# A change to a kernel

A Trainium2 kernel in raw Bass. Each change is traced through the code before it is run; then its result is given, and at the end why.

## The inputs

From the reference program:

~~~python
kernel_name = 'mk_audio_tower_d2_tok_audfeat512_r4_de65a2'
~~~

The reference program's inputs, by name, type and shape:

~~~text
x: float32 [32, 256, 7]
L0_tok_W: float32 [128, 4680]
L0_tok_b: float32 [128]
L0_attn_Wq: float32 [128, 128]
L0_attn_bq: float32 [128]
L0_attn_Wk: float32 [128, 128]
L0_attn_bk: float32 [128]
L0_ffn_Wr: float32 [128, 8]
L0_ffn_br: float32 [8]
L0_ffn_W1: float32 [8, 128, 512]
L0_ffn_b1: float32 [8, 512]
L0_ffn_W2: float32 [8, 512, 128]
L0_ffn_b2: float32 [8, 128]
L1_attn_Wq: float32 [128, 128]
L1_attn_bq: float32 [128]
L1_attn_Wk: float32 [128, 128]
L1_attn_bk: float32 [128]
L1_attn_Wv: float32 [128, 128]
L1_attn_bv: float32 [128]
L1_attn_Wo: float32 [128, 128]
L1_attn_bo: float32 [128]
L1_attn_rel_k: float32 [137, 16]
L1_attn_rel_v: float32 [137, 16]
L1_ffn_gate_w: float32 [64, 128]
L1_ffn_w1: float32 [64, 128, 64]
L1_ffn_w3: float32 [64, 128, 64]
L1_ffn_w2: float32 [64, 64, 128]
L1_ffn_sw1: float32 [128, 128]
L1_ffn_sw3: float32 [128, 128]
L1_ffn_sw2: float32 [128, 128]
~~~

## The kernel

This version passes the check below. Parts that the changes do not touch are left out, as marked.

~~~python
import concourse.bass as bass
from concourse import mybir
from contextlib import ExitStack
import numpy as np
FP32 = mybir.dt.float32
FP32R = mybir.dt.float32r
BF16 = mybir.dt.bfloat16
U32 = mybir.dt.uint32
ALU = mybir.AluOpType
ACT = mybir.ActivationFunctionType
AX = mybir.AxisListType
P = 128
B, T, CIN, D = 32, 256, 7, 128
L = T - 1
ROWS = (P, L - P)
C = CIN + 1
NT = 2 * B
EPS = 1e-5
G = 4
class Bench:
# ... lines 21 to 30 left out
    def sb(self, name, shape, dt=FP32):
        return self.stack.enter_context(self.nc.sbuf_tensor(f"{self.stage}_{name}", shape, dt))
    def ps(self, name, shape, dt=FP32):
        return self.stack.enter_context(self.nc.psum_tensor(f"{self.stage}_{name}", shape, dt))
    def sem(self, name):
        self.sems.append(self.nc.alloc_semaphore(f"{self.stage}_{name}"))
        return self.sems[-1]
class Ahead:
    def __init__(self, bench, tensors):
        self.loaded, self.tensors = bench.sem("loaded"), tensors
        self.sb = {name: bench.sb(name, shape) for name, (shape, _) in tensors.items()}
    def start(self, nc):
        with nc.Block() as block:
            @block.sync
            def _(sp):
                for name, (_, src) in self.tensors.items():
                    sp.dma_start(self.sb[name][:], src).then_inc(self.loaded, 16)
    def wait(self, eng):
        eng.wait_ge(self.loaded, 16 * len(self.tensors))
class Chain:
    def __init__(self, eng, sem, base=0):
        self.eng, self.sem, self.n = eng, sem, base
    def __call__(self, instruction):
        instruction.then_inc(self.sem, 1)
        self.n = self.n + 1
        self.eng.wait_ge(self.sem, self.n)
def outer(nc_eng, out, left, right, n, a, c):
    return nc_eng.tensor_tensor(
        out,
        left.unsqueeze(3).to_broadcast([P, n, a, c]),
        right.unsqueeze(2).to_broadcast([P, n, a, c]),
        ALU.mult)
THREE = ((0, 0), (0, 1), (1, 0))
def rest(engine, out, value, rounded):
    return engine.tensor_tensor(out, value, rounded.bitcast(FP32), ALU.subtract)
class Steps:
    def __init__(self, n, unroll):
        self.passes, self.unroll = n // unroll, unroll
    def run(self, engine, step, ahead):
        for n in range(-ahead, self.unroll):
            step(n // self.unroll, n % self.unroll)
        with engine.Fori(1, self.passes - 1) as i:
            for j in range(self.unroll):
                step(i, j)
        for j in range(self.unroll):
            step(self.passes - 1, j)
    def later(self, i, j, k):
        i, j = i + (j + k) // self.unroll, (j + k) % self.unroll
# ... lines 79 to 89 stand in the diff
        dt_sb = m.sb("dt", [P, 2])
# ... lines 91 to 99 stand in the diff
        r2v = m.sb("r2v", [P, 2, C ** 3])
        q2v = m.sb("q2v", [P, 2, C ** 3])
        r2v_p = [m.sb(f"r2v_{k}", [P, 2, C ** 3], FP32R) for k in "hl"]
        feat = [m.sb(f"feat_{k}", [P, 2, NA, P], FP32R) for k in "hl"]
        feat_low = m.sb("feat_low", [P, 2, 2, P], FP32R)
        w = m.sb("w", [P, NA + 2, C * D])
        w_p = [m.sb(f"w_{k}", [P, NA, C * D], FP32R) for k in "hl"]
        w_low_h, w_low_p = (m.sb(f"w_low_{k}", [P, 2, C * D], FP32R) for k in "hp")
        after_r = m.sb("after_r", [P, T], FP32R)
        bias = m.sb("bias", [P, D])
        a3 = w[:, 2, :].rearrange("p (s f) -> p s f", s=2)
        prod = w[:, 0:2, :].rearrange("p s (c o) -> p s c o", c=C)
        inc = m.sb("inc", [P, 2, D])
        a3_ps = m.ps("a3_ps", [P, 2, NA, P])
        low_ps = m.ps("low_ps", [P, 2, 2, P])
        small_ps = m.ps("small_ps", [P, 512])
        main_ps = [m.ps(f"main_ps{s}", [P, C * D]) for s in range(2)]
        e1_ps = main_ps[0]
        h_ps = small_ps[:, 0:2 * D].rearrange("p (s d) -> p s d", s=2)
        e2_ps = small_ps[:, 2 * D:2 * D + 2 * C * C]
        x_in, w_in, zeroed = m.sem("x_in"), m.sem("w_in"), m.sem("zeroed")
        vec, v_ready, e1_ready = m.sem("vec"), m.sem("v_ready"), m.sem("e1_ready")
        pre_ready, vq_ready, q2_pre_ready = m.sem("pre_ready"), m.sem("vq_ready"), m.sem("q2_pre_ready")
        e2_ready, low_ready, q2_ready = m.sem("e2_ready"), m.sem("low_ready"), m.sem("q2_ready")
        r2v_ready, q2v_ready = m.sem("r2v_ready"), m.sem("q2v_ready")
        r2v_round, r2v_rest = m.sem("r2v_round"), m.sem("r2v_rest")
        acc_ready, sum_ready = m.sem("acc_ready"), m.sem("sum_ready")
        w_round, w_rest = m.sem("w_round"), m.sem("w_rest")
        a3_ready, feat_round, feat_rest = m.sem("a3_ready"), m.sem("feat_round"), m.sem("feat_rest")
        main_ready, prod_ready, inc_ready = m.sem("main_ready"), m.sem("prod_ready"), m.sem("inc_ready")
        h_ready, h_done = m.sem("h_ready"), m.sem("h_done")
# ... lines 131 to 145 stand in the diff
            @block.vector
# ... lines 147 to 156 stand in the diff
                        v[0:n, :, s, 1:C],
                        x1[0:n, s, :].rearrange("p (b c) -> p b c", c=CIN),
                        x0[0:n, s, :].rearrange("p (b c) -> p b c", c=CIN), ALU.subtract)
# ... lines 160 to 196 stand in the diff
                    nc.vector.tensor_tensor(a3[:, s, :], a3_ps[:, s].rearrange("p j c -> p (j c)"), q2v[:, s, :],
                                            ALU.add).then_inc(sum_ready, 1)
                def combine(b, s, first=False):
                    dve.wait_ge(main_ready, 2 * b + s + 1)
                    if not first:
                        dve.wait_ge(inc_ready, 2 * b + s - 1)
                    nc.vector.tensor_tensor(
                        prod[:, s], main_ps[s][:].rearrange("p (c o) -> p c o", c=C),
                        vt[:, bass.ds(2 * b + s, 1), :].rearrange("p n c -> p (n c)").unsqueeze(2)
                        .to_broadcast([P, C, D]), ALU.mult).then_inc(prod_ready, 1)
                    dve.wait_ge(prod_ready, 2 * b + s + 1)
                    if s == 0 and not first:
                        dve.wait_ge(h_ready, b)
                    nc.vector.tensor_reduce(inc[:, s, :], prod[:, s].rearrange("p c o -> p o c"),
                                            AX.X, ALU.add).then_inc(inc_ready, 1)
                def finish(b):
                    dve.wait_ge(h_ready, b + 1)
                    nc.vector.tensor_tensor(h[:, bass.ds(2 * b, 2), :], h_ps,
                                            bias[:].unsqueeze(1).to_broadcast([P, 2, D]),
                                            ALU.add).then_inc(h_done, 1)
                    dve.wait_ge(h_done, b + 1)
                    for s in range(2):
                        nc.vector.bn_stats(stats[:, bass.ds(2 * b + s, 1), :].rearrange("p n k -> p (n k)"),
                                           h[:, bass.ds(2 * b + s, 1), :].rearrange("p n k -> p (n k)"))
                def feat_remainder(b, s):
                    dve.wait_ge(feat_round, 2 * b + s + 1)
# ... lines 223 to 237 stand in the diff
                features(1)
                feat_remainder(0, 1)
                total(1, 0)
                combine(0, 0, first=True)
                total(1, 1)
                feat_remainder(1, 0)
                features(2)
                combine(0, 1, first=True)
                feat_remainder(1, 1)
                total(2, 0)
                combine(1, 0)
                total(2, 1)
# ... lines 250 to 256 stand in the diff
                    combine(b, 0)
                    total(b + 1, 1)
# ... lines 259 to 264 stand in the diff
                combine(B - 2, 0)
                total(B - 1, 1)
                finish(B - 3)
                feat_remainder(B - 1, 0)
                combine(B - 2, 1)
                feat_remainder(B - 1, 1)
                combine(B - 1, 0)
                finish(B - 2)
                combine(B - 1, 1)
                finish(B - 1)
            @block.gpsimd
            def _(pool):
                vt = tile_view(v)
                def outer_q2(b, first=False):
                    pool.wait_ge(q2_ready, b + 1)
                    if not first:
                        pool.wait_ge(sum_ready, 2 * b)
                    outer(nc.gpsimd, q2v[:].rearrange("p n (a c) -> p n a c", c=C), q2[:],
                          vt[:, bass.ds(2 * b, 2), :], 2, C * C, C).then_inc(q2v_ready, 1)
# ... lines 284 to 296 stand in the diff
                    act.wait_ge(r2v_ready, b + 1)
                    nc.scalar.activation(r2v_p[0][:], r2v[:], ACT.Copy).then_inc(r2v_round, 1)
                def evacuate(b, s, first=False):
                    act.wait_ge(a3_ready, 2 * b + s + 1)
                    if not first:
                        act.wait_ge(main_ready, 2 * b - 1 + s)
                        act.wait_ge(feat_rest, 2 * b + s)
# ... lines 304 to 310 stand in the diff
                act.wait_ge(feat_rest, 1)
                evacuate(0, 1, first=True)
                rounded(1)
                evacuate(1, 0)
                rounded(2)
                evacuate(1, 1)
                with nc.scalar.Fori(1, B - 2) as b:
                    evacuate(b + 1, 0)
                    rounded(b + 2)
# ... lines 320 to 337 stand in the diff
                    if not first:
                        pe.wait_ge(feat_rest, 2 * b - 1 + s)
                    to = a3_ps[:, s].rearrange("p j c -> p (j c)")
                    for k in range(2):
                        if s == 1:
                            nc.tensor.matmul(to, after_r[:, P:T], r2v_p[k][:, 0, :], start=(k == 0), stop=False)
                        last = nc.tensor.matmul(to, after_r[:, 0:P], r2v_p[k][:, s, :],
# ... lines 345 to 358 left out
                def main(b, s, half, first=False):
# ... lines 360 to 364 left out
                    for j in range(NA):
                        for fk, wk in THREE:
                            nc.tensor.matmul(main_ps[s][:, cols], feat[fk][:, s, j, :], w_p[wk][:, j, cols],
# ... lines 368 to 373 left out
                def running_sum(b, first=False, ahead=3):
                    pe.wait_ge(q2_ready, b + ahead)
                    pe.wait_ge(inc_ready, 2 * b + 2)
                    if not first:
                        pe.wait_ge(h_done, b)
                    nc.tensor.matmul(h_ps[:, 0, :], upto[:, 0:P], inc[:, 0, :], start=True, stop=True)
                    nc.tensor.matmul(h_ps[:, 1, :], upto[:, P:T], inc[:, 0, :], start=True, stop=False)
# ... lines 381 to 386 stand in the diff
                nc.tensor.matmul(e1[:, :, 1, :], after[:, P:T], v[:, :, 0, :], start=False, stop=False,
# ... lines 388 to 394 stand in the diff
                turn(0, 0, first=True)
                turn(0, 1)
                pe.wait_ge(w_rest, 1)
                level2(1, first=True)
# ... lines 399 to 443 left out
def norm_factors(nc, stats, mean, rstd, stage):
    with Bench(nc, stage) as m:
        spread = m.sb("spread", [P, NT])
        var = m.sb("var", [P, NT])
        vec, var_ready, std_ready = m.sem("vec"), m.sem("var_ready"), m.sem("std_ready")
# ... lines 449 to 451 left out
            def _(dve):
                link = Chain(dve, vec)
                link(nc.vector.tensor_tensor(mean[:], mean_e, mean_o, ALU.add))
                link(nc.vector.tensor_scalar(mean[:], mean[:], 0.5, None, ALU.mult))
                link(nc.vector.tensor_tensor(spread[:], mean_e, mean_o, ALU.subtract))
                link(nc.vector.scalar_tensor_tensor(spread[:], spread[:], 0.25, spread[:],
                                                    ALU.mult, ALU.mult))
                link(nc.vector.tensor_tensor(var[:], m2_e, m2_o, ALU.add))
                link(nc.vector.scalar_tensor_tensor(var[:], var[:], 1.0 / D, spread[:],
                                                    ALU.mult, ALU.add))
                nc.vector.tensor_scalar(var[:], var[:], EPS, None, ALU.add).then_inc(var_ready, 1)
                dve.wait_ge(std_ready, 1)
                nc.vector.reciprocal(rstd[:], var[:])
            @block.scalar
            def _(act):
                act.wait_ge(var_ready, 1)
                nc.scalar.activation(var[:], var[:], ACT.Sqrt).then_inc(std_ready, 1)
# ... lines 469 to 477 left out
def fuzzy_attention(nc, K, h, mean, rstd, stats, wq, bq, wk, bk, behind):
    ident = K["ident"]
    INV = 1.0 / 0.3
    U = 8
    steps = Steps(B, U)
    later, old = steps.later, steps.old
    with Bench(nc, "fuz") as m:
        def ring(name, shape, n=2):
# ... lines 486 to 491 left out
        neg_max, total, inv, rise_by, fall_by = (ring(n, [P, 2]) for n in (
# ... lines 493 to 496 left out
        w_in = m.sem("w_in")
        (x_ready, turned, xT_ready, qk_done, qk_ready, score_done, max_ready, e_ready, inv_ready, by_ready,
         fall_ready, f_ready, fT_done, fT_ready, out_done, h_ready) = (m.sem(n) for n in (
# ... lines 500 to 505 left out
        with nc.Block() as block:
            @block.sync
            def _(sp):
                for dst, src in ((wq_sb, wq), (wk_sb, wk), (bq_sb, bq), (bk_sb, bk)):
                    sp.dma_start(dst[:], src).then_inc(w_in, 16)
                behind(sp)
                sp.wait_ge(w_in, 64)
            @block.vector
            def _(dve):
# ... lines 515 to 527 left out
                def factors(i, j):
# ... lines 529 to 533 left out
                    nc.vector.reciprocal(inv[r][:], total[r][:]).then_inc(inv_ready, 1)
# ... lines 535 to 565 left out
            def _(act):
# ... lines 567 to 577 left out
                def read_turned(i, j):
# ... lines 579 to 582 left out
                    nc.scalar.activation(xT[j % 2][:], turn_ps[:, 0, :], ACT.Copy).then_inc(xT_ready, 1)
# ... lines 584 to 600 left out
                def read_fT(i, j):
# ... lines 602 to 605 left out
                    nc.scalar.activation(fT[r][:], fT_ps[r][:], ACT.Copy).then_inc(fT_ready, 1)
# ... lines 607 to 676 left out
def clear_slots(x_slots, results, zeros, cleared, eng):
    per, again = zeros.shape[1] // D, 4
    n = per * again
    for r in range(0, SLOTS, P * n):
        eng.dma_start(x_slots[r:r + P * n, :].rearrange("(p k n) d -> p k (n d)", p=P, k=again),
                      zeros[:].unsqueeze(1).to_broadcast([P, again, per * D])).then_inc(cleared, 16)
    for y_slots, rows in results:
        eng.dma_start(y_slots[rows:rows + 1, :], zeros[0:1, 0:D]).then_inc(cleared, 16)
def router_logits(nc, K, h, mean, rstd, logits, gate, gate_bias, n_exp, stage):
    ident = K["ident"]
    with Bench(nc, stage) as m:
# ... lines 688 to 693 left out
        w_in, x_ready, turned, xT_ready, logit_done, read = (m.sem(n) for n in (
# ... lines 695 to 698 left out
        with nc.Block() as block:
            @block.sync
            def _(sp):
                sp.dma_start(gate_sb[:], gate).then_inc(w_in, 16)
                if gate_bias is not None:
                    sp.dma_start(bias[:], gate_bias.partition_broadcast(P)).then_inc(w_in, 16)
                sp.wait_ge(w_in, 16 * loads)
# ... lines 706 to 732 left out
            def _(act):
                def step(i, j):
                    g = 2 * i + j
                    act.wait_ge(turned, g + 1)
                    if old(i, j, 2):
                        act.wait_ge(logit_done, g - 1)
                    nc.scalar.activation(xT[j][:], turn_ps[j][:], ACT.Copy).then_inc(xT_ready, 1)
                steps.run(nc.scalar, step, 0)
# ... lines 741 to 766 left out
def route_top1(nc, K, logits, scatter_at, gather_at, tile_expert):
    wide = [P, NT, E0]
    with Bench(nc, "route0") as m:
        best, first, slot = m.sb("best", [P, NT]), m.sb("first", [P, NT]), m.sb("slot", [P, NT])
        work, onehot = m.sb("work", wide), m.sb("onehot", wide)
        onehot_b = m.sb("onehot_b", wide, BF16)
        total = m.sb("total", wide)
# ... lines 774 to 780 left out
        vec, onehot_ready, counted = m.sem("vec"), m.sem("onehot_ready"), m.sem("counted")
        with nc.Block() as block:
            @block.vector
            def _(dve):
# ... lines 785 to 811 left out
                upto, k, flip2 = n_tiles, 1, 0
                while k < E0:
# ... lines 814 to 816 left out
                    upto, flip2, k = nxt, 1 - flip2, 2 * k
# ... lines 818 to 831 left out
            def _(pe):
                pe.wait_ge(onehot_ready, 1)
                nc.tensor.matmul(within_ps[:], K["after_b"][:], onehot_b[:], start=True, stop=True)
                nc.tensor.matmul(total_ps[:], K["ones_b"][:], onehot_b[:], start=True, stop=True)\
                    .then_inc(counted, 1)
def scatter_rows(nc, h, mean, rstd, x_slots, scatter_at, n_to, stage):
    with Bench(nc, stage) as m:
# ... lines 839 to 841 left out
        x_ready, tick_ready = m.sem("x_ready"), m.sem("tick_ready")
        sent = [m.sem(f"sent{j}") for j in range(G)]
        with nc.Block() as block:
            @block.vector
            def _(dve):
                def rows(i, first=False):
                    for j in range(G):
                        if not first:
                            dve.wait_ge(sent[j], 16 * n_to * i)
                        nc.vector.tensor_copy(at[j][:].unsqueeze(2), scatter_at[:, 0:n_to, bass.ds(i * G + j, 1)])
                        normalise(nc, x[j][:], h, mean, rstd, i * G + j).then_inc(x_ready, 1)
                rows(0, first=True)
                with nc.vector.Fori(1, NT // G) as i:
                    rows(i)
            @block.gpsimd
            def _(pool):
                nc.gpsimd.memset(tick[:], 0.0).then_inc(tick_ready, 1)
                pool.wait_ge(tick_ready, 1)
                with nc.gpsimd.Fori(0, NT // G) as i:
                    for j in range(G):
                        pool.wait_ge(tick_ready, i * G + j + 1)
                        pool.wait_ge(x_ready, i * G + j + 1)
                        nc.gpsimd.tensor_tensor(tick[:, 1:2], tick[:, 0:1], tick[:, 0:1], ALU.mult)\
                            .then_inc(tick_ready, 1)
                        for k in range(n_to):
                            nc.gpsimd.indirect_dma_start(
                                x_slots[:], bass.IndirectOffsetOnAxis(ap=at[j][:, k:k + 1], axis=0),
                                x[j][:], None).then_inc(sent[j], 16)
                for j in range(G):
                    pool.wait_ge(sent[j], 16 * n_to * (NT // G))
def gather_rows(nc, h, stats, y_slots, gather_at, weight, n_from, stage):
    with Bench(nc, stage) as m:
# ... lines 874 to 876 left out
        at_ready, h_ready, tick_ready = m.sem("at_ready"), m.sem("h_ready"), m.sem("tick_ready")
        got = [m.sem(f"got{j}") for j in range(2 * G)]
# ... lines 879 to 907 left out
            def _(pool):
                nc.gpsimd.memset(tick[:], 0.0).then_inc(tick_ready, 1)
                pool.wait_ge(tick_ready, 1)
                with nc.gpsimd.Fori(0, NT // W) as i:
                    for j in range(W):
                        pool.wait_ge(tick_ready, i * W + j + 1)
                        pool.wait_ge(at_ready, i * W + j + 1)
                        nc.gpsimd.tensor_tensor(tick[:, 1:2], tick[:, 0:1], tick[:, 0:1], ALU.mult)\
                            .then_inc(tick_ready, 1)
                        for k in range(n_from):
                            nc.gpsimd.indirect_dma_start(
                                y[j][:, k, :], None, y_slots[:],
                                bass.IndirectOffsetOnAxis(ap=at[j][:, k:k + 1], axis=0)).then_inc(got[j], 16)
def experts_top1(nc, K, x_slots, y_slots, tile_expert, loaded):
    ident = K["ident"]
    HC = HID0 // P
    WIDE = HID0 + HC
    with Bench(nc, "exp0") as m:
# ... lines 926 to 935 left out
        x_in = [m.sem(f"x_in{j}") for j in range(4)]
        y_out = [m.sem(f"y_out{j}") for j in range(4)]
        turned, xT_ready, w1_ready, w2_ready, hid_done, hid_a, hid_v, y_done, y_ready = (m.sem(n) for n in (
# ... lines 939 to 941 left out
        with nc.Block() as block:
            @block.sync
            def _(sp):
                def load(n, j):
                    sp.dma_start(x[j][:], x_slots[bass.ds(n * P, P), :]).then_inc(x_in[j], 16)
                def step(i, j):
# ... lines 948 to 952 left out
                    sp.dma_start(y_slots[bass.ds(n * P, P), :], y[j][:]).then_inc(y_out[j], 16)
# ... lines 954 to 958 left out
                loaded.wait(sp)
            def hidden(eng, relu, i, j, k, ready):
                n = 4 * i + j
                eng.wait_ge(hid_done, n + 1)
                eng.wait_ge(w1_ready, n + 1)
                if old(i, j, 2):
                    eng.wait_ge(y_done, n - 1)
# ... lines 966 to 971 left out
            def _(dve):
# ... lines 973 to 1001 left out
                loaded.wait(dve)
                run(nc.vector, step, 3)
            @block.scalar
            def _(act):
                def read_turned(i, j):
# ... lines 1007 to 1010 left out
                    nc.scalar.activation(xT[j % 2][:], turn_ps[j % 2][:, 0:P], ACT.Copy).then_inc(xT_ready, 1)
                def weights(i, j):
# ... lines 1013 to 1016 left out
                    nc.scalar.activation(w2n[j % 2][:], w2_sb[:, bass.ds(ex, 1), :].rearrange("p a n -> p (a n)"),
                                         ACT.Copy).then_inc(w2_ready, 1)
# ... lines 1019 to 1026 left out
                loaded.wait(act)
                run(nc.scalar, step, 2)
            @block.tensor
            def _(pe):
                def turn(i, j):
                    n = 4 * i + j
                    pe.wait_ge(x_in[j], 16 * i + 16)
                    if old(i, j, 2):
                        pe.wait_ge(xT_ready, n - 1)
                    nc.tensor.transpose(turn_ps[j % 2][:, 0:P], x[j][:], ident[:]).then_inc(turned, 1)
# ... lines 1037 to 1068 left out
H, HD, MAX_REL = 8, 16, 68
HALF = 8
BQ = 2 * HALF
NBLK = T // BQ
GB = 4
NGRP = NBLK // GB
REACH = MAX_REL - 1
# ... lines 1076 to 1092 left out
def relative_attention(nc, K, h, mean, rstd, stats, o_rows, q_rows, weights):
    SCALE = 1.0 / float(D) ** 0.5
    ident = K["ident"]
    with Bench(nc, "rel") as m:
# ... lines 1097 to 1141 left out
        with nc.Block() as block:
# ... lines 1143 to 1293 left out
            def _(act):
                def read_x(b):
                    act.wait_ge(xT_done, b + 1)
                    nc.scalar.activation(xT[:], pa[:, 0, :], ACT.Copy).then_inc(xT_ready, 1)
# ... lines 1298 to 1312 left out
                def round_keys(b, g):
# ... lines 1314 to 1316 left out
                    nc.scalar.activation(k_grp_p[g % 2][0][:], k_grp[g % 2][:], ACT.Copy).then_inc(kh_ready, 1)
                def read_eT(b, g):
                    act.wait_ge(t_done, NGRP * b + g + 1)
                    nc.scalar.activation(eT[:, 0:2], t_ps[:, 0:2], ACT.Copy).then_inc(eT_a, 1)
# ... lines 1321 to 1351 left out
            def _(pool):
                wide = [P, 2 * NBLK, H, HALF]
                def queries(b, r, k):
                    wide = [P, 2 * NBLK, H, HALF]
                    pool.wait_ge(ql_ready, b + 1)
                    nc.gpsimd.tensor_tensor(
                        q_head[r][k][:],
                        q_p[k][:].bitcast(FP32).rearrange("p (n i) -> p n i", i=HALF).unsqueeze(2).to_broadcast(wide),
                        mask16[:].unsqueeze(1).unsqueeze(3).to_broadcast(wide), ALU.mult).then_inc(qh_ready, 1)
# ... lines 1361 to 1385 left out
            def _(dve):
# ... lines 1387 to 1389 left out
                def q_remainder(b):
                    dve.wait_ge(q_ready, b + 1)
                    rest(nc.vector, q_p[1][:], qT[:], q_p[0][:]).then_inc(ql_ready, 1)
                def positions(b, r):
                    wide = [P, 2 * NBLK, H, HALF]
                    dve.wait_ge(q_in, 16 * HALF * (b + 1))
                    nc.vector.tensor_tensor(
                        q_pos[r][:], q_rep[:].rearrange("p h (n i) -> p n h i", i=HALF),
                        mask16[:].unsqueeze(1).unsqueeze(1).to_broadcast(wide), ALU.mult).then_inc(qp_ready, 1)
                def keys_remainder(b, g):
                    dve.wait_ge(kh_ready, NGRP * b + g + 1)
                    rest(nc.vector, k_grp_p[g % 2][1][:], k_grp[g % 2][:], k_grp_p[g % 2][0][:]).then_inc(kl_ready, 1)
# ... lines 1402 to 1488 left out
def choose_and_send(nc, K, h, shift, rstd, x_slots, gather_at, weight, gate_w):
    ident = K["ident"]
    CT = 512 // E1N
    N = NT // CT
    wide, small = [P, CT, E1N], [P, TOPK1, CT]
    steps = Steps(N, 2)
    later, old = steps.later, steps.old
    with Bench(nc, "send") as m:
# ... lines 1497 to 1503 left out
        first = m.sb("first", small, BF16)
        both = [m.sb(f"both{j}", wide, BF16) for j in range(2)]
        before = m.sb("before", [P, E1N])
# ... lines 1507 to 1514 left out
        (w_in, vec, x_ready, turned, xT_ready, logit_done, logit_read, both_ready, sig_ready,
         count_done, at_ready, tick_ready) = (
            m.sem(n) for n in (
                "w_in vec x_ready turned xT_ready logit_done logit_read both_ready sig_ready "
                "count_done at_ready tick_ready").split())
        sent = [m.sem(f"sent{j}") for j in range(2)]
        PER_CHUNK = 16 * TOPK1 * CT
        LINKS_A, LINKS_B = 14, 18
        with nc.Block() as block:
            @block.sync
            def _(sp):
                sp.dma_start(gate_sb[:], gate_w).then_inc(w_in, 16)
                sp.wait_ge(w_in, 16)
            @block.vector
            def _(dve):
                def choose(i, j):
# ... lines 1531 to 1548 left out
                    nc.vector.tensor_tensor(both[j][:], mask[:], K["real"][:, bass.ds(c * CT, CT)].unsqueeze(2)
                                            .to_broadcast(wide), ALU.mult).then_inc(both_ready, 1)
# ... lines 1551 to 1611 left out
            def _(act):
# ... lines 1613 to 1628 left out
                def read_logits(i, j):
# ... lines 1630 to 1633 left out
                    nc.scalar.activation(logits[:], logit_ps[:], ACT.Copy).then_inc(logit_read, 1)
# ... lines 1635 to 1684 left out
def experts_top2(nc, K, x_slots, y_slots, w13, w2):
    ident = K["ident"]
    RT = 2 * CAP // P
    N = E1N // 2
    U = 4
    steps = Steps(N, U)
    later, old, run = steps.later, steps.old, steps.run
    with Bench(nc, "exp1") as m:
# ... lines 1693 to 1701 left out
        x_in = [m.sem(f"x_in{j}") for j in range(U)]
        y_out = [m.sem(f"y_out{j}") for j in range(U)]
        turned, xT_ready, up_done, gate_ready, half_ready, hid_ready, y_done, y_ready = (
            m.sem(n) for n in "turned xT_ready up_done gate_ready half_ready hid_ready y_done y_ready".split())
        with nc.Block() as block:
            @block.sync
            def _(sp):
                def load(i, j):
                    n = U * i + j
                    sp.dma_start(x[j][:], x_slots[bass.ds(n * 2 * CAP, 2 * CAP), :].rearrange("(t p) d -> p t d", p=P))\
                        .then_inc(x_in[j], 16)
                    sp.dma_start(wu[j][:], w13[bass.ds(n * 2 * D, 2 * D), :].rearrange("(e p) k -> p e k", p=P))\
                        .then_inc(x_in[j], 16)
                    sp.dma_start(wd[j][:], w2[bass.ds(n * 2 * HID1, 2 * HID1), :]).then_inc(x_in[j], 16)
# ... lines 1716 to 1729 left out
            def _(pe):
                def turn(i, j):
                    n = U * i + j
                    pe.wait_ge(x_in[j], 48 * i + 48)
# ... lines 1734 to 1772 left out
            def _(act):
                def read_turned(i, j):
# ... lines 1775 to 1778 left out
                    nc.scalar.activation(xT[j % 2][:], turn_ps[j % 2][:], ACT.Copy).then_inc(xT_ready, 1)
# ... lines 1780 to 1819 left out
def gather_and_share(nc, K, h, shift, rstd, y_slots, gather_at, weight, sw1, sw3, sw2, out):
    ident = K["ident"]
# ... lines 1822 to 1824 left out
    with Bench(nc, "final") as m:
# ... lines 1826 to 1832 left out
        turn_ps, p1, p3, py = ([m.ps(f"{n}{j}", [P, G, P]) for j in range(2)] for n in ("turn_ps", "p1", "p3", "py"))
        (w_in, x_ready, turned, xT_ready, up_done, gate_ready, half_ready, hid_ready, y_done, at_ready, tick_ready,
         first_added, shared_added, h_ready, stored) = (m.sem(n) for n in (
             "w_in x_ready turned xT_ready up_done gate_ready half_ready hid_ready y_done at_ready tick_ready "
             "first_added shared_added h_ready stored").split())
        got = [m.sem(f"got{j}") for j in range(2)]
        with nc.Block() as block:
            @block.sync
            def _(sp):
                def step(i, j):
                    g = 2 * i + j
                    sp.wait_ge(h_ready, g + 1)
                    for s in range(2):
                        sp.dma_start(out[bass.ds(2 * g, 2), s * P:s * P + ROWS[s], :].rearrange("b p d -> p b d"),
                                     h[0:ROWS[s], bass.ds(g * G, G), :]
                                     .rearrange("p (b s) d -> p b s d", s=2)[:, :, s, :]).then_inc(stored, 16)
                for dst, src in ((sw1_sb, sw1), (sw3_sb, sw3), (sw2_sb, sw2)):
                    sp.dma_start(dst[:], src).then_inc(w_in, 16)
                steps.run(nc.sync, step, 0)
                sp.wait_ge(w_in, 48)
                sp.wait_ge(stored, 32 * (NT // G))
            @block.gpsimd
            def _(pool):
                def step(i, j):
                    g = 2 * i + j
                    pool.wait_ge(tick_ready, g + 1)
                    pool.wait_ge(at_ready, g + 1)
                    nc.gpsimd.tensor_tensor(tick[:], tick[:], tick[:], ALU.mult).then_inc(tick_ready, 1)
                    for t in range(G):
                        for k in range(TOPK1):
                            nc.gpsimd.indirect_dma_start(
                                y[j][:, t, k, :], None, y_slots[:],
                                bass.IndirectOffsetOnAxis(ap=at[j][:, k, t:t + 1], axis=0)).then_inc(got[j], 16)
                nc.gpsimd.memset(tick[:], 0.0).then_inc(tick_ready, 1)
                steps.run(nc.gpsimd, step, 0)
            @block.scalar
            def _(act):
# ... lines 1870 to 1876 left out
                def read_turned(i, j):
# ... lines 1878 to 1881 left out
                    nc.scalar.activation(xT[j][:], turn_ps[j][:], ACT.Copy).then_inc(xT_ready, 1)
# ... lines 1883 to 1898 left out
            def _(dve):
                def indices(i, j):
                    nc.vector.tensor_copy(at[j][:], gather_at[:, :, bass.ds((2 * i + j) * G, G)]).then_inc(at_ready, 1)
# ... lines 1902 to 1908 left out
                def finish(i, j):
# ... lines 1910 to 1913 left out
                    flat = "p g d -> p (g d)"
                    nc.vector.tensor_tensor(hid[:], gate[:], p1[j][:].rearrange(flat), ALU.mult).then_inc(half_ready, 1)
                    dve.wait_ge(half_ready, g + 1)
                    nc.vector.tensor_tensor(hid[:], hid[:], p3[j][:].rearrange(flat), ALU.mult).then_inc(hid_ready, 1)
# ... lines 1918 to 1934 left out
            def _(pe):
# ... lines 1936 to 1959 left out
                def step(i, j):
                    if later(i, j, 0):
                        up(i, j)
                    if later(i, j, 1):
                        turn(*later(i, j, 1))
                    if later(i, j, 0):
# ... lines 1966 to 1987 stand in the diff
        def _(sp):
            sp.wait_ge(cleared, 16 * CLEARS)
LOWS = C * C + C + 1
def shape_tables():
    f = np.float32
    p, col = np.arange(P)[:, None], np.arange(T)[None, :]
    after = (col > p).astype(f)
    real = np.ones((P, NT), f)
    real[ROWS[1]:, 1::2] = 0
# ... lines 1997 to 2000 left out
    inc = {
# ... lines 2002 to 2020 left out
def layouts(a):
    W, NLOW = a["L0_tok_W"], C + C * C + C ** 3
    def level(lo, hi):
        return W[:, lo:hi].reshape(D, (hi - lo) // C, C).transpose(1, 2, 0).reshape(-1, C * D)
    twice = np.tile(np.concatenate([level(C + C * C, NLOW), level(C, C + C * C), level(0, C)]), (2, 1))
    w_low = np.zeros((2 * P, C * D), np.float32)
# ... lines 2027 to 2034 left out
    far_keys[:, :T - BQ - REACH] = np.tile(rel_k[0], H)[:, None]
    far_keys[:, T + REACH:] = np.tile(rel_k[2 * MAX_REL], H)[:, None]
# ... lines 2037 to 2071 left out
        to, back = q.sb("to", [P, 1, NT], U32), q.sb("back", [P, 1, NT], U32)
# ... lines 2073 to 2087 left out
            def _(dve):
                nc.vector.scalar_tensor_tensor(shift[:], mean[:], -1.0, rstd[:], ALU.mult, ALU.mult)
# ... lines 2090 to 2092 left out
def build(nc, t, w, out):
    in_bf16 = ("after_b", "ones_b")
# ... lines 2095 to 2098 left out
    q_rows = [nc.dram_tensor(f"q_rows{r}", (P, T), FP32, kind="Internal").ap() for r in range(2)]
    with Bench(nc, "all") as m:
        h = m.sb("h", [P, NT, D])
        stats, mean, rstd = m.sb("stats", [P, NT, 6]), m.sb("mean", [P, NT]), m.sb("rstd", [P, NT])
        cleared = m.sem("cleared")
# ... lines 2104 to 2111 stand in the diff
            norm_factors(nc, stats, mean, rstd, "norm1")
            await_cleared(nc, cleared)
        with Bench(nc, "attn") as attn:
            weights = attention_weights(attn, w)
            moe0(nc, K, h, mean, rstd, stats, x_slots, y0_slots, w, weights)
            norm_factors(nc, stats, mean, rstd, "norm2")
            relative_attention(nc, K, h, mean, rstd, stats, o_rows, q_rows, weights)
        norm_factors(nc, stats, mean, rstd, "norm3")
        moe1(nc, K, h, mean, rstd, x_slots, y1_slots, w, out)
def kernel(**inputs):
# ... lines 2122 to 2128 left out
        return nc.dram_tensor(name, a.shape, mybir.dt.from_np(a.dtype), kind="ExternalInput").ap()
    tables = {n: dram(f"table_{n}", a) for n, a in shape_tables().items()}
# ... lines 2131 to 2135 left out
~~~

## The check

Each version is built for the chip and then run in the instruction-level simulator with its race detector on. The run must end, and the outputs must be finite and agree with the reference within bounds. A version can fail by a data race, a semaphore race, a deadlock, NaN or inf, wrong values, a read of memory that it has not written, or a refusal by the build. The simulator fills memory that was never written with NaN and refuses most reads of bytes that still belong to an earlier tile.

## Change 1, to the kernel above

~~~diff
--- before.py
+++ after.py
@@ -79,11 +79,15 @@
         return None if isinstance(i, int) and not 0 <= i < self.passes else (i, j)
     def old(self, i, j, k):
         return not isinstance(i, int) or self.unroll * i + j >= k
-def signature_tokens(nc, K, h, stats, x_t, step_time, w_main, w_low, tok_b):
+def signature_tokens(nc, K, h, stats, x_t, step_time, w_main, w_low, tok_b, consts):
     NA = C ** 3 // P
     LOW = C ** 2 + C + 1
     TURN = P // 4
+    EVEN = ROWS[1] // 16 * 16
+    PARTS = ((0, 0, P), (1, 0, EVEN), (1, EVEN, ROWS[1]))
+    XS = 16 * (2 * len(PARTS) + 1)
     after, upto, ident = K["after"], K["upto"], K["ident"]
+    early, late, narrow, c_in = consts
     with Bench(nc, "tok") as m:
         x0 = m.sb("x0", [P, 2, B * CIN])
         x1 = m.sb("x1", [P, 2, B * CIN])
@@ -91,9 +95,9 @@
         v = m.sb("v", [P, B, 2, C])
         v_r, v_q = m.sb("v_r", [P, B, 2, C]), m.sb("v_q", [P, B, 2, C])
         g1 = m.sb("g1", [P, B, 2, C])
-        g1v = m.sb("g1v", [P, NT, C, C])
-        r2_pre = m.sb("r2_pre", [P, NT, C, C])
-        q2_pre = m.sb("q2_pre", [P, NT, C, C])
+        g1v = m.sb("g1v", [P, 2, C, C])
+        r2_pre = m.sb("r2_pre", [P, 2, C, C])
+        q2_pre = m.sb("q2_pre", [P, 2, C, C])
         low = m.sb("low", [P, 2, P + TURN])
         low2 = low[:, :, 0:2 * LOW].rearrange("p s (k f) -> p s k f", k=2)
         q2 = m.sb("q2", [P, 2, C * C])
@@ -131,15 +135,16 @@
         with nc.Block() as block:
             @block.sync
             def _(sp):
-                sp.dma_start(x0[:, 0, :], x_t[0:P, :]).then_inc(x_in, 16)
-                sp.dma_start(x1[:, 0, :], x_t[1:P + 1, :]).then_inc(x_in, 16)
-                sp.dma_start(x0[0:ROWS[1], 1, :], x_t[P:L, :]).then_inc(x_in, 16)
-                sp.dma_start(x1[0:ROWS[1], 1, :], x_t[P + 1:T, :]).then_inc(x_in, 16)
+                for s, lo, hi in PARTS:
+                    sp.dma_start(x0[lo:hi, s, :], x_t[s * P + lo:s * P + hi, :]).then_inc(x_in, 16)
+                    sp.dma_start(x1[lo:hi, s, :], x_t[s * P + lo + 1:s * P + hi + 1, :]).then_inc(x_in, 16)
                 sp.dma_start(dt_sb[:], step_time).then_inc(x_in, 16)
+                early(sp)
                 for j in range(NA):
                     sp.dma_start(w[:, j, :], w_main[j * P:(j + 1) * P, :]).then_inc(w_in, 16)
                 sp.dma_start(w[:, NA:NA + 2, :], w_low.rearrange("(k p) c -> p k c", p=P)).then_inc(w_in, 16)
                 sp.dma_start(bias[:], tok_b.partition_broadcast(P)).then_inc(w_in, 16)
+                late(sp)
                 sp.wait_ge(w_in, 16 * (NA + 2))
             def tile_view(t):
                 return t[:].rearrange("p b s c -> p (b s) c")
@@ -147,10 +152,9 @@
             def _(dve):
                 link = Chain(dve, vec)
                 link(nc.vector.memset(v[:], 0.0))
-                nc.vector.tensor_copy(after_r[:], after[:])
                 link(nc.vector.memset(low[:], 0.0))
                 nc.vector.memset(low2[:, :, :, LOW - 1:LOW], 1.0)
-                dve.wait_ge(x_in, 16 * 5)
+                dve.wait_ge(x_in, XS)
                 for s in range(2):
                     n = ROWS[s]
                     nc.vector.tensor_tensor(
@@ -160,37 +164,46 @@
                     link(nc.vector.tensor_copy(v[:, :, s, 0:1],
                                                dt_sb[:, s:s + 1].unsqueeze(1).to_broadcast([P, B, 1])))
                 nc.vector.memset(q2[:], 0.0).then_inc(v_ready, 1)
+                dve.wait_ge(c_in, 16 * EARLY)
+                nc.vector.tensor_copy(after_r[:], after[:])
                 e1 = e1_ps[:, 0:NT * C].rearrange("p (b s c) -> p b s c", b=B, s=2)
                 dve.wait_ge(e1_ready, 1)
                 link(nc.vector.scalar_tensor_tensor(g1[:], v[:], 0.5, e1, ALU.mult, ALU.add))
-                for div, scale, v_s in ((4.0, 1.0 / 6.0, v_q), (3.0, 0.5, v_r)):
+                vt, g1t = tile_view(v), tile_view(g1)
+                def products(b):
+                    outer(nc.vector, g1v[:], g1t[:, bass.ds(2 * b, 2), :], vt[:, bass.ds(2 * b, 2), :], 2, C, C)
+                    outer(nc.vector, r2_pre[:], tile_view(v_r)[:, bass.ds(2 * b, 2), :], vt[:, bass.ds(2 * b, 2), :],
+                          2, C, C).then_inc(pre_ready, 1)
+                for div, scale, v_s in ((3.0, 0.5, v_r), (4.0, 1.0 / 6.0, v_q)):
                     link(nc.vector.scalar_tensor_tensor(v_s[:], v[:], 1.0 / div, e1, ALU.mult, ALU.add))
                     last = nc.vector.tensor_scalar(v_s[:], v_s[:], scale, None, ALU.mult)
                     if v_s is v_q:
                         last.then_inc(vq_ready, 1)
                     else:
                         link(last)
-                link(outer(nc.vector, g1v[:], tile_view(g1), tile_view(v), NT, C, C))
-                link(outer(nc.vector, r2_pre[:], tile_view(v_r), tile_view(v), NT, C, C))
-                nc.vector.memset(inc[:], 0.0).then_inc(pre_ready, 1)
-                vt, g1t = tile_view(v), tile_view(g1)
+                        products(0)
+                nc.vector.memset(inc[:], 0.0)
                 def twice(ap, n):
                     return ap.unsqueeze(2).to_broadcast([P, 2, 2, n])
-                def features(b, first=False):
+                def features(b, first=False, final=False):
                     dve.wait_ge(e2_ready, b + 1)
+                    dve.wait_ge(pre_ready, b + 1)
                     e2 = e2_ps.rearrange("p (s k) -> p s k", s=2)
                     flat = "p n a c -> p n (a c)"
                     nc.vector.tensor_tensor(low2[:, :, :, 0:C * C], twice(e2, C * C),
-                                            twice(r2_pre[:, bass.ds(2 * b, 2)].rearrange(flat), C * C), ALU.add)
+                                            twice(r2_pre[:].rearrange(flat), C * C), ALU.add)
                     nc.vector.tensor_copy(low2[:, :, :, C * C:C * C + C], twice(g1t[:, bass.ds(2 * b, 2), :], C))\
                         .then_inc(low_ready, 1)
                     if not first:
                         dve.wait_ge(q2v_ready, b)
-                    nc.vector.scalar_tensor_tensor(q2[:], e2, 0.5, q2_pre[:, bass.ds(2 * b, 2)].rearrange(flat),
+                    dve.wait_ge(q2_pre_ready, b + 1)
+                    nc.vector.scalar_tensor_tensor(q2[:], e2, 0.5, q2_pre[:].rearrange(flat),
                                                    ALU.mult, ALU.add).then_inc(q2_ready, 1)
                     dve.wait_ge(low_ready, b + 1)
                     outer(nc.vector, r2v[:].rearrange("p n (a c) -> p n a c", c=C), low[:, :, 0:C * C],
                           vt[:, bass.ds(2 * b, 2), :], 2, C * C, C).then_inc(r2v_ready, 1)
+                    if not final:
+                        products(b + 1)
                 def total(b, s):
                     dve.wait_ge(acc_ready, 2 * b + s + 1)
                     dve.wait_ge(q2v_ready, b + 1)
@@ -223,15 +236,16 @@
                     rest(nc.vector, feat[1][:, s], a3_ps[:, s], feat[0][:, s])
                     rest(nc.vector, feat_low[0:LOW, s, 1, :], low_ps[0:LOW, s, 1, :],
                          feat_low[0:LOW, s, 1, :]).then_inc(feat_rest, 1)
+                features(0, first=True)
                 dve.wait_ge(w_in, 16 * (NA + 2))
-                dve.wait_ge(w_round, 1)
-                rest(nc.vector, w_p[1][:], w[:, 0:NA, :], w_p[0][:])
+                for j in range(NA):
+                    dve.wait_ge(w_round, j + 1)
+                    rest(nc.vector, w_p[1][:, j, :], w[:, j, :], w_p[0][:, j, :])
+                dve.wait_ge(w_round, NA + 1)
                 for k in range(2):
                     last = nc.vector.scalar_tensor_tensor(w_low_p[:, k, :], w_low_h[:, k, :].bitcast(FP32),
                                                           K["low_part"][:, k:k + 1], w[:, NA + k, :], ALU.mult, ALU.add)
                 last.then_inc(w_rest, 1)
-                dve.wait_ge(q2_pre_ready, 1)
-                features(0, first=True)
                 total(0, 0)
                 total(0, 1)
                 feat_remainder(0, 0)
@@ -250,7 +264,7 @@
                 finish(0)
                 feat_remainder(2, 0)
                 features(3)
-                with nc.vector.Fori(2, B - 2) as b:
+                with nc.vector.Fori(2, B - 3) as b:
                     combine(b - 1, 1)
                     feat_remainder(b, 1)
                     total(b + 1, 0)
@@ -259,6 +273,14 @@
                     finish(b - 1)
                     feat_remainder(b + 1, 0)
                     features(b + 2)
+                combine(B - 4, 1)
+                feat_remainder(B - 3, 1)
+                total(B - 2, 0)
+                combine(B - 3, 0)
+                total(B - 2, 1)
+                finish(B - 4)
+                feat_remainder(B - 2, 0)
+                features(B - 1, final=True)
                 combine(B - 3, 1)
                 feat_remainder(B - 2, 1)
                 total(B - 1, 0)
@@ -284,13 +306,21 @@
                 def r2v_remainder(b):
                     pool.wait_ge(r2v_round, b + 1)
                     rest(nc.gpsimd, r2v_p[1][:], r2v[:], r2v_p[0][:]).then_inc(r2v_rest, 1)
+                def q2_product(b):
+                    outer(nc.gpsimd, q2_pre[:], tile_view(v_q)[:, bass.ds(2 * b, 2), :], vt[:, bass.ds(2 * b, 2), :],
+                          2, C, C).then_inc(q2_pre_ready, 1)
+                def batch(b, first=False, final=False):
+                    pool.wait_ge(q2_ready, b + 1)
+                    if not final:
+                        q2_product(b + 1)
+                    r2v_remainder(b)
+                    outer_q2(b, first)
                 pool.wait_ge(vq_ready, 1)
-                outer(nc.gpsimd, q2_pre[:], tile_view(v_q), vt, NT, C, C).then_inc(q2_pre_ready, 1)
-                outer_q2(0, first=True)
-                r2v_remainder(0)
-                with nc.gpsimd.Fori(1, B) as b:
-                    r2v_remainder(b)
-                    outer_q2(b)
+                q2_product(0)
+                batch(0, first=True)
+                with nc.gpsimd.Fori(1, B - 1) as b:
+                    batch(b)
+                batch(B - 1, final=True)
             @block.scalar
             def _(act):
                 def rounded(b):
@@ -304,7 +334,8 @@
                     nc.scalar.activation(feat[0][:, s], a3_ps[:, s], ACT.Copy)
                     nc.scalar.activation(feat_low[:, s], low_ps[:, s], ACT.Copy).then_inc(feat_round, 1)
                 act.wait_ge(w_in, 16 * (NA + 2))
-                nc.scalar.activation(w_p[0][:], w[:, 0:NA, :], ACT.Copy)
+                for j in range(NA):
+                    nc.scalar.activation(w_p[0][:, j, :], w[:, j, :], ACT.Copy).then_inc(w_round, 1)
                 nc.scalar.activation(w_low_h[:], w[:, NA:NA + 2, :], ACT.Copy).then_inc(w_round, 1)
                 rounded(0)
                 evacuate(0, 0, first=True)
@@ -320,18 +351,18 @@
                     evacuate(b + 1, 1)
                 evacuate(B - 1, 0)
                 evacuate(B - 1, 1)
+                narrow(act)
             @block.tensor
             def _(pe):
                 def level2(b, first=False):
                     if not first:
                         pe.wait_ge(h_done, b - 2)
+                    pe.wait_ge(pre_ready, b + 1)
                     gv = g1v[:].rearrange("p n a c -> p n (a c)")
-                    nc.tensor.matmul(e2_ps[:, 0:64], after[:, 0:P], gv[:, bass.ds(2 * b, 1), :],
-                                     start=True, stop=True)
-                    nc.tensor.matmul(e2_ps[:, 64:128], after[:, P:T], gv[:, bass.ds(2 * b, 1), :],
-                                     start=True, stop=False)
-                    nc.tensor.matmul(e2_ps[:, 64:128], after[:, 0:P], gv[:, bass.ds(2 * b + 1, 1), :],
-                                     start=False, stop=True).then_inc(e2_ready, 1)
+                    nc.tensor.matmul(e2_ps[:, 0:64], after[:, 0:P], gv[:, 0, :], start=True, stop=True)
+                    nc.tensor.matmul(e2_ps[:, 64:128], after[:, P:T], gv[:, 0, :], start=True, stop=False)
+                    nc.tensor.matmul(e2_ps[:, 64:128], after[:, 0:P], gv[:, 1, :], start=False, stop=True)\
+                        .then_inc(e2_ready, 1)
                 def accumulate(b, s, first=False):
                     if s == 0:
                         pe.wait_ge(r2v_rest, b + 1)
@@ -381,6 +412,7 @@
                     nc.tensor.matmul(h_ps[:, 1, :], upto[:, 0:P], inc[:, 1, :], start=False,
                                      stop=True).then_inc(h_ready, 1)
                 pe.wait_ge(v_ready, 1)
+                pe.wait_ge(c_in, 16 * EARLY)
                 e1 = e1_ps[:, 0:NT * C].rearrange("p (b s c) -> p b s c", b=B, s=2)
                 nc.tensor.matmul(e1[:, :, 0, :], after[:, 0:P], v[:, :, 0, :], start=True, stop=False,
                                  skip_group_check=True)
@@ -388,7 +420,6 @@
                                  skip_group_check=True)
                 nc.tensor.matmul(e1[:, :, 1, :], after[:, 0:P], v[:, :, 1, :], start=False,
                                  stop=True, skip_group_check=True).then_inc(e1_ready, 1)
-                pe.wait_ge(pre_ready, 1)
                 level2(0, first=True)
                 accumulate(0, 0, first=True)
                 accumulate(0, 1, first=True)
@@ -1966,22 +1997,25 @@
                         down(i, j)
                 pe.wait_ge(w_in, 48)
                 steps.run(nc.tensor, step, 1)
-def load_constants(nc, K, tables, in_bf16, zeros):
-    with Bench(nc, "const") as m:
-        const_in = m.sem("const_in")
-        wide = {n: m.sb(f"wide_{n}", list(K[n].shape)) for n in in_bf16}
-        with nc.Block() as block:
-            @block.sync
-            def _(sp):
-                for name in K:
-                    sp.dma_start((wide.get(name) or K[name])[:], tables[name]).then_inc(const_in, 16)
-                sp.wait_ge(const_in, 16 * len(K))
-            @block.vector
-            def _(dve):
-                nc.vector.memset(zeros[:], 0.0)
-                dve.wait_ge(const_in, 16 * len(K))
-                for name in in_bf16:
-                    nc.vector.tensor_copy(K[name][:], wide[name][:])
+EARLY_NAMES = ("after", "upto", "ident", "low_part")
+EARLY = len(EARLY_NAMES)
+def constant_loads(nc, bench, K, tables, in_bf16, const_in):
+    wide = {n: bench.sb(f"wide_{n}", list(K[n].shape)) for n in in_bf16}
+    def load(names):
+        def issue(eng):
+            for name in names:
+                eng.dma_start((wide.get(name) or K[name])[:], tables[name]).then_inc(const_in, 16)
+        return issue
+    def narrow(act):
+        act.wait_ge(const_in, 16 * len(K))
+        for name in in_bf16:
+            nc.scalar.activation(K[name][:], wide[name][:], ACT.Copy)
+    return load(EARLY_NAMES), load([n for n in K if n not in EARLY_NAMES]), narrow, const_in
+def clear_zeros(nc, zeros, zeroed):
+    with nc.Block() as block:
+        @block.vector
+        def _(dve):
+            nc.vector.memset(zeros[:], 0.0).then_inc(zeroed, 1)
 def await_cleared(nc, cleared):
     with nc.Block() as block:
         @block.sync
@@ -2104,8 +2138,10 @@
         K = {n: m.sb(f"k_{n}", list(a.shape), BF16 if n in in_bf16 else FP32) for n, a in t.items()}
         with Bench(nc, "early") as early:
             zeros = early.sb("zeros", [P, 4 * D])
-            load_constants(nc, K, t, in_bf16, zeros)
-            signature_tokens(nc, K, h, stats, w["x_t"], w["step_time"], w["w_main"], w["w_low"], w["tok_b"])
+            const_in, zeroed = early.sem("const_in"), early.sem("zeroed")
+            clear_zeros(nc, zeros, zeroed)
+            consts = constant_loads(nc, early, K, t, in_bf16, const_in)
+            signature_tokens(nc, K, h, stats, w["x_t"], w["step_time"], w["w_main"], w["w_low"], w["tok_b"], consts)
             norm_factors(nc, stats, mean, rstd, "norm0")
             fuzzy_attention(nc, K, h, mean, rstd, stats, w["fuz_wq"], w["fuz_bq"], w["fuz_wk"], w["fuz_bk"],
                             lambda sp: clear_slots(x_slots, [(y0_slots, SLOTS0), (y1_slots, SLOTS1)], zeros, cleared, sp))
~~~

### Trace

1. The hunks in order.
 - Signature: new argument `consts`; `EVEN`, `PARTS`, `XS`; `early, late, narrow, c_in` unpacked.
 - `g1v`, `r2_pre`, `q2_pre` shrink from `NT` to 2 tiles.
 - Sync block: x loads split by `PARTS`; `early(sp)` before the w loads, `late(sp)` after them.
 - Vector start: `after_r` copy moved behind a wait on `c_in`; wait `XS`.
 - Vector: `products(b)` per batch, v_r made before v_q, `pre_ready` counted per batch; `features` gets two new waits and a trailing `products(b + 1)`.
 - Vector: `features(0)` moved ahead of the weight remainders; `w_round` counted per j.
 - Vector loop ends one trip earlier, with that trip peeled.
 - Pool: `q2_product`, `batch`.
 - Scalar: per-j rounding; `narrow(act)`.
 - Tensor: `level2` waits on `pre_ready`; `c_in` wait before e1.
 - `load_constants` becomes `constant_loads` and `clear_zeros`; the call site makes `const_in` and `zeroed`.

2. x loads. `ROWS[1]` = 255 - 128 = 127, `EVEN` = 112. `PARTS` = (0,0,128), (1,0,112), (1,112,127). For s=1, x0 takes rows 128..239 and 240..254; x1 takes 129..240 and 241..255, within T = 256. That is six loads plus `dt_sb`, 7 x 16 = 112 = `XS`. The wait takes the whole total, so no partial count is involved.

3. g1v and r2_pre with one slot. `products(0)` runs in the `else` branch after `link(last)` for v_r, and g1 was linked before, so its inputs are complete. It ends with `.then_inc(pre_ready, 1)`, giving 1. PE `level2(0)` waits for 1 and reads g1v. Does `products(1)` overwrite g1v while `level2(0)` reads it? `features(0)` opens with `dve.wait_ge(e2_ready, b + 1)`, incremented by the last matmul of `level2(0)`, so no. r2_pre is read by the low2 add, and `dve.wait_ge(low_ready, b + 1)` stands before `products(b + 1)`. The next features, `features(b + 1)`, waits `pre_ready` b+2 before reading. Middle trip b=10: `products(11)` makes `pre_ready` 12; `level2(11)` and `features(11)` wait for 12. Those closures hold.

4. q2_pre with one slot. Pool `q2_product(0)` follows `vq_ready`. `features(0)` waits `q2_pre_ready` 1, reads q2_pre, and increments `q2_ready` to 1. `batch(0)` waits `q2_ready` 1, then `q2_product(1)` overwrites. The same holds for b=30: `q2_product(31)` waits `q2_ready` 31. `batch(31, final=True)` makes no product 32. Each read and overwrite is ordered both ways.

5. Could the new waits form a cycle? `features(0)` needs `level2(0)`, which needs only `pre_ready` 1, e1 and `c_in`. Its q2 needs `q2_pre_ready` 1, from Pool, which waits only for `vq_ready`. Vector then waits for `w_in` and `w_round` 1 to 5 (NA = 512/128 = 4, plus the low one), all issued by Scalar before `rounded(0)`. `rounded(0)` feeds `r2v_remainder(0)`, then `outer_q2(0)`, then `total(0,0)`. PE `level2(1)` follows `w_rest` 1 and needs `pre_ready` 2, produced earlier on Vector at the end of `features(0)`. In the steady loop `level2(b+2)` waits `h_done` b, and Vector's `finish(b-1)` comes after `features(b+1)`, which already made `pre_ready` b+3. No cycle shows in the printed order.

6. Loop bounds. `Fori(1, self.passes - 1)` followed by a step at `passes - 1` shows an exclusive end. `Fori(2, B - 3)` runs b = 2..28; the peeled lines are b = 29: `combine(28,1)`, `feat_remainder(29,1)`, `total(30,0)`, `combine(29,0)`, `total(30,1)`, `finish(28)`, `feat_remainder(30,0)`, `features(31, final=True)`. They match the loop body, and g1t is never indexed at tile 64.

7. Weights. a3 and prod alias w[:, 0:3]. `total(0,0)` writes a3 after the Vector reads of w, and Scalar's reads of w are complete by `w_round` 5, which Vector waited for. `features(0)` writes low, q2 and r2v, and through `products(1)` g1v and r2_pre, none of them w. r2v is rewritten in `features(1)` after `e2_ready` 2; PE issued `level2(1)` only after `accumulate(0,0)` waited `r2v_rest` 1. Safe.

8. Constants. `load(EARLY_NAMES)` issues four DMAs for after, upto, ident and low_part, each `.then_inc(const_in, 16)`. `late(sp)` issues the remaining K names, among them after_b, ones_b and real, with the same `.then_inc(const_in, 16)`. Vector has `dve.wait_ge(c_in, 16 * EARLY)` and PE has `pe.wait_ge(c_in, 16 * EARLY)`, both for 64. Does 64 mean that the four early tables landed?

9. Between the two groups the sync queue has only `dma_start` lines for w, w_low and bias; the only printed wait, `sp.wait_ge(w_in, 16 * (NA + 2))`, comes after `late(sp)`. So late DMAs can be in flight while an early one is unfinished, and nothing makes `late(sp)` wait for the readers of 64. The Trainium skill, on DMA bandwidth and descriptors, states that completion is not FIFO per issuing engine and that two in-flight DMAs sharing a semaphore can satisfy a count before the earlier one has fully landed. With three early tables complete (48) and the fourth at 15, one late increment meets 64. On HWDGE a late DMA using fewer than 16 engines even posts 16 - k at once.

10. Does another wait cover it? PE's first matmul reading `after` is preceded only by `v_ready` and `c_in`. `v_ready` depends on `x_in`, which says nothing about const_in. Vector's `after_r` copy stands directly after its `c_in` wait. The later `w_in` wait counts a different semaphore and is not taken before these reads. The w loads lying between the groups make overtaking less likely, but they impose no order. The suspicion stays: increments from different DMAs can meet the wait for 64.

11. Remaining places. `narrow(act)` waits the full `16 * len(K)`, a sound count, and copies fp32 to bf16 in SBUF on Scalar. `zeroed` has no waiter in the printed lines; the memset sits in its own Block, ahead of the one that uses zeros. The `wide` buffers live longer, but the three product buffers each shrink from 16 KiB to 512 bytes per partition. The memset of inc loses its increment; the later writer of inc is also Vector, behind the wait on `low_ready` in `features(0)`, and PE reads it after `inc_ready`.

12. Weighing. The one-slot buffers, riskiest at first sight, are closed by `e2_ready`, `pre_ready`, `low_ready`, `q2_ready` and `q2_pre_ready`. The one fault left is the prefix wait of 64 on a semaphore that unfenced later DMAs also raise. It exists on every schedule as an ambiguous wait, and it is met early, at the e1 matmul or the `after_r` copy. A data race on `after` would be its consequence. Forecast: a semaphore race on `const_in`; the remaining chance is that the detector accepts same-queue DMAs as ordered.

Verdict before the run: it fails with a semaphore race (chance of passing: 25 in 100).

### Result

The version failed with a semaphore race.

~~~text
SemaphoreRace: SP (I-85) increments semaphore 101:early_const_in from 64 to 80 and is not ordered after DVE (I-115)'s wait for it >= 64, which can be met by SP (I-75) (incremented it to 16), SP (I-76) (incremented it to 32), SP (I-77) (incremented it to 48), SP (I-78) (incremented it to 64) and also by SP (I-76) (incremented it to 32), SP (I-77) (incremented it to 48), SP (I-78) (incremented it to 64) and this update: on hardware the wait may pass after either.
~~~

## Trying a fix

Step 9 found this fault: early_const_in, semaphore 101, counts both groups. DVE (I-115) waits for 64, meant for I-75 to I-78; the late load I-85 can supply 16 of it. The late group needs its own semaphore, with narrow waiting on both.

~~~diff
--- before.py
+++ after.py
@@ -2002,14 +2002,16 @@
 def constant_loads(nc, bench, K, tables, in_bf16, const_in):
     wide = {n: bench.sb(f"wide_{n}", list(K[n].shape)) for n in in_bf16}
-    def load(names):
+    late_in = bench.sem("late_in")
+    def load(names, landed):
         def issue(eng):
             for name in names:
-                eng.dma_start((wide.get(name) or K[name])[:], tables[name]).then_inc(const_in, 16)
+                eng.dma_start((wide.get(name) or K[name])[:], tables[name]).then_inc(landed, 16)
         return issue
     def narrow(act):
-        act.wait_ge(const_in, 16 * len(K))
+        act.wait_ge(const_in, 16 * EARLY)
+        act.wait_ge(late_in, 16 * (len(K) - EARLY))
         for name in in_bf16:
             nc.scalar.activation(K[name][:], wide[name][:], ACT.Copy)
-    return load(EARLY_NAMES), load([n for n in K if n not in EARLY_NAMES]), narrow, const_in
+    return load(EARLY_NAMES, const_in), load([n for n in K if n not in EARLY_NAMES], late_in), narrow, const_in
 def clear_zeros(nc, zeros, zeroed):
     with nc.Block() as block:
~~~

Now only the four early loads raise const_in, so 64 means that all four have landed. The late loads raise late_in, whose one wait takes its whole total, and narrow still covers every table before the block ends. One more semaphore is held during the early bench, which likely fits. The larger risk is a second fault in the one-slot products or the reordered remainders, hidden by the first; steps 3 to 7 found those closed. Chance of passing: 82 in 100.

The patched version failed with a data race.

~~~text
RaceCondition: Single-core race (core 0)
WRITE(tok_w) without proper synchronization with prior op READ(tok_w) which is DVE instruction #27, but this WRITE is only synchronized with DVE instructions through #22.
Prior Instruction I-145 : DVE TensorTensor wait:S[tok_w_round]>=3 out=[dt.float32r@tok_w_l_set+2048:[[4096, 128], [1, 1024]]] in=[dt.float32@tok_w_set+2048:[[6144, 128], [1, 1024]], dt.float32@tok_w_h_set+2048:[[4096, 128], [1, 1024]]] op=AluOpType.subtract 
Current Instruction I-153 : DVE TensorTensor wait:S[tok_q2v_ready]>=1 out=[dt.float32@tok_w_set+2048:[[6144, 128], [1, 512]]] in=[dt.float32@tok_a3_ps_set:[[1024, 128], [1, 512]], dt.float32@tok_q2v_set:[[1024, 128], [1, 512]]] op=AluOpType.add  update:S[tok_sum_ready]++1
~~~

### A second try, on top of the first

The run stops at no semaphore race on const_in: that fault is gone, and one that it hid shows. I-153, from total(0, 0), writes a3, the first 512 columns of w[:, 2, :], hence offset 2048 = 2 x 1024. I-145 is the remainder for j = 2, DVE instruction #27, which reads those columns. The write is synchronized only through #22. The change moved features(0, first=True) ahead of the remainders; before, its waits on low_ready and later counts stood between them and total(0, 0). Now the waits on w_round come before their reads and say nothing of those reads' completion. The repair needs a DVE wait after the last read of w. w_rest is raised by the second w_low_p instruction, the last reader, so one wait there covers all six.

~~~diff
--- before.py
+++ after.py
@@ -247,4 +247,5 @@
                                                           K["low_part"][:, k:k + 1], w[:, NA + k, :], ALU.mult, ALU.add)
                 last.then_inc(w_rest, 1)
+                dve.wait_ge(w_rest, 1)
                 total(0, 0)
                 total(0, 1)
~~~

DVE raises w_rest itself, in the instruction just before the wait, so the wait can always be met and adds no cycle. It puts all four remainders and both low products before total(0, 0), and so before combine, which writes prod over w[:, 0:2]. The count of 1 is the whole total. Waits on `low_ready` and `pre_ready` already separate Vector's own accesses in the reuse of low, g1v and r2_pre. A third fault in left-out code is the remaining risk. Chance of passing: 83 in 100.

The patched version passed the check.

The pass confirms both patches together, and neither alone; the patched version was not run on a chip. They cure both reported faults. `narrow` also waits for 64 on `const_in`, more order than its copies need. The second try names `low_ready` and `pre_ready` for the reuse of `g1v`; what keeps `products(b + 1)` from overwriting it under `level2(b)` is the wait on `e2_ready`, as step 3 found. The second cause calls `a3` the first 512 columns of `w[:, 2, :]`; those are `a3[:, 0, :]`, while `a3` is all 1024.

## Why change 1 failed

For a wait for at least a count, an increment that the wait did not count is safe when it is ordered after the wait, or after the increments that the wait counted; the late loads were ordered after neither. In the kernel before change 1, `load_constants` waited for the total, `16 * len(K)`.

The second rule is that a write over bytes read earlier must be ordered after that read's completion, and the check asks for this within Vector too. Program order on the engine did not satisfy it: a wait that covers the read, or an explicit drain, has to stand before the write. Before change 1, `features(0, first=True)` stood between the remainders and `total(0, 0)` and brought such waits.

A chip could be harmed by the first fault: the Trainium skill on DMA says that two in-flight DMAs sharing a semaphore can meet a count before the earlier one has landed. `after` could then be read stale by the `after_r` copy or the e1 matmul. Whether a chip would show the second was not tried.

The trace in hindsight. The forecast was right. Steps 8 and 9 decided it, and step 9's arithmetic holds: 48 + 15 + 1 = 64. The result settles step 12's doubt whether the detector takes loads on one queue as ordered: for this wait on `const_in` it did not take their increments as ordered. PE's equal wait was likely exposed too.

Step 7 is where the trace fell short. It saw that `a3` and `prod` alias `w[:, 0:3]`, but took Vector's program order as enough between its reads of `w` and the write of `total(0, 0)`. The second run refused that, so step 12's "The one fault left" is false, and the first try's forecast leaned on the same finding.

Recounted and sound are `XS` = 112, the peeled trip at b = 29 and the shrink from 16384 to 512 bytes per partition. Step 5's finding of no cycle rests partly on PE's loop, which is left out, and step 10's "less likely" is a guess. The patched version keeps the one-slot buffers and their waits, which backs steps 3 and 4.

To carry over. When one batch of DMA loads is split so that some readers wait for only the first part, check whether later loads raise the same semaphore without being ordered after that wait or after the increments that it counts. A wait for the full total on a semaphore of its own is safe from this. When work is moved, check also which waits moved with it: a buffer that aliases another may have relied on them, even between two instructions of one engine.
